# A change to a kernel

A Trainium2 kernel in Tile. Each change is traced through the code before it is run; then its result is given, and at the end why.

## The inputs

From the reference program:

~~~python
kernel_name = 'mk_hybrid_d1_jaxref_r8_bd9ab5'
~~~

The reference program's inputs, by name, type and shape:

~~~text
L0_attn_a_x: float32 [4, 1024, 256]
L0_attn_a_lora_start_indices: int32 [4]
L0_attn_a_Wq: float32 [256, 256]
L0_attn_a_Aq: float32 [4, 16, 256]
L0_attn_a_Bq: float32 [4, 256, 16]
L0_attn_a_Wk: float32 [256, 256]
L0_attn_a_Ak: float32 [4, 16, 256]
L0_attn_a_Bk: float32 [4, 256, 16]
L0_attn_a_Wv: float32 [256, 256]
L0_attn_a_Av: float32 [4, 16, 256]
L0_attn_a_Bv: float32 [4, 256, 16]
L0_attn_a_Wo: float32 [256, 256]
L0_attn_a_Ao: float32 [4, 16, 256]
L0_attn_a_Bo: float32 [4, 256, 16]
L0_attn_b_w_in: float32 [256, 1288]
L0_attn_b_conv_w: float32 [768, 4]
L0_attn_b_conv_b: float32 [768]
L0_attn_b_dt_bias: float32 [8]
L0_attn_b_A_log: float32 [8]
L0_attn_b_D: float32 [8]
L0_attn_b_norm_w: float32 [512]
L0_attn_b_w_out: float32 [512, 256]
L0_ffn_Wr: float32 [256, 4]
L0_ffn_br: float32 [4]
L0_ffn_Wg: float32 [4, 256, 1024]
L0_ffn_Wu: float32 [4, 256, 1024]
L0_ffn_Wd: float32 [4, 1024, 256]
~~~

## The kernel

This version passes the check below. Parts that the changes do not touch are left out, as marked.

~~~python
import math
from contextlib import ExitStack
import numpy as np
import concourse.bass as bass
import concourse.tile as tile
from concourse import mybir
from concourse._compat import with_exitstack
F32 = mybir.dt.float32
F32R = mybir.dt.float32r
I32 = mybir.dt.int32
AF = mybir.ActivationFunctionType
ALU = mybir.AluOpType
AX = mybir.AxisListType
P = 128
NB, SEQ, D = 4, 1024, 256
NBLK = SEQ // P
NH, DK = 16, 16
HG = NH // 4
NLORA, RANK = 4, 16
LR = NLORA * RANK
NE, DFF = 4, 1024
DIN, DST, DCONV, NMH, HD = 512, 128, 4, 8, 64
NCC = (DIN + 2 * DST) // P
EPS = 1e-5
MASKED = -1e30
TB = 512
NTOK = NB * SEQ
W_ROW = 2 * D + 2
FT = 256
NT = NTOK // FT + NE - 1
REG = NTOK + FT
OOB = 1 << 24
def bcast(ap, axis, n):
    a = ap.unsqueeze(axis)
    shape = list(a.shape)
    shape[axis] = n
    return a.to_broadcast(shape)
@with_exitstack
def hybrid_block(ctx: ExitStack, tc: tile.TileContext, t, out: bass.AP):
    nc = tc.nc
    keep = ctx.enter_context(tc.tile_pool(name="keep", bufs=1))
    psum_now = {}
    def psum_pool(name, two, one):
        pool = tc.tile_pool(name=name, bufs=1, space=bass.MemoryType.PSUM)
        psum_now.update(two=two, one=one)
        return pool
    def ps2(name):
        return psum_now["pool"].tile([P, 2, 512], F32, tag="two", name=name, bufs=psum_now["two"])
    def ps1(name):
        return psum_now["pool"].tile([P, 512], F32, tag="one", name=name, bufs=psum_now["one"])
    mats = keep.tile([P, 2, P], F32, tag="mats", name="mats")
    nc.sync.dma_start(mats, t["mats"].rearrange("m p c -> p m c"))
# ... lines 53 to 60 stand in the diff
    nc.gpsimd.dma_start(br, t["br"].partition_broadcast(P))
    def counted(shape, pattern, name, base=0, by_partition=0):
        i = keep.tile([P, *shape], I32, tag=f"{name}_i", name=f"{name}_i")
        nc.gpsimd.iota(i, pattern=pattern, base=base, channel_multiplier=by_partition)
        f = keep.tile([P, *shape], F32, tag=name, name=name)
        nc.vector.tensor_copy(f, i)
        return f
    rank = counted([NE], [[-1, NE]], "rank", base=NE)
    region = counted([NE], [[REG, NE]], "region", base=-1)
    which = counted([NE], [[1, NE]], "which")
    tile_no = counted([NT], [[1, NT]], "tile_no")
    in_tile = counted([NT, FT // P], [[0, NT], [P, FT // P]], "in_tile", by_partition=1)
    token_no = keep.tile([P, NTOK // P], I32, tag="token_no", name="token_no")
    nc.gpsimd.iota(token_no, pattern=[[P, NTOK // P]], base=0, channel_multiplier=1)
    goes_on = keep.tile([P, NE, 4], F32, tag="goes_on", name="goes_on")
    nc.vector.memset(goes_on, 1.0)
    nc.vector.memset(goes_on[:, :, 0:1], 0.0)
    def evacuate(n, dst, src):
        if n % 2:
# ... lines 80 to 85 stand in the diff
        mv = pool.tile([P, n, 2], F32, tag="ln_mv", name=f"mv_{name}", bufs=2)
        rstd = pool.tile([P, n], F32, tag="ln_rstd", name=f"rstd_{name}", bufs=2)
# ... lines 88 to 95 stand in the diff
            )
    def transposed(xln, dst, name):
        for k in range(2):
            pt = ps1(f"xT_{name}_{k}")
            for i in range(4):
                nc.tensor.transpose(pt[:, i * P : (i + 1) * P], xln[:, i, k * P : (k + 1) * P], ident)
            evacuate(k, dst[:, k, :], pt)
    sorted_rows = tc.dram_tile([NE * REG, W_ROW], F32, name="sorted_rows")
    x_mid = tc.dram_tile([NTOK, D], F32, name="x_mid")
    blank = keep.tile([P, W_ROW], F32, tag="blank", name="blank")
    nc.vector.memset(blank, 0.0)
    def clear_ends(cnt, name):
        at = small([NE], "at", name)
        nc.vector.tensor_tensor(at, cnt, region, ALU.add)
        nc.vector.tensor_single_scalar(at, at, 1.0, op=ALU.add)
        at_i = small([NE], "at_i", name, I32)
        nc.vector.tensor_copy(at_i, at)
        for e in range(NE):
            row = nc.scalar.value_load(at_i[0:1, e : e + 1], min_val=0, max_val=NE * REG - FT)
            nc.scalar.dma_start(
                sorted_rows[bass.ds(row, FT), :].rearrange("(i p) w -> p i w", p=P), bcast(blank, 1, FT // P)
            )
# ... lines 118 to 124 stand in the diff
        nc.vector.memset(counts["now"], 0.0)
    def send(rows, tok0, name):
        xln = rows[:, :, 0:D]
        layernorm(keep, rows[:, :, D : 2 * D], xln, f"f{name}")
        xT = small([2, TB], "xT_r", name, bufs=1)
        transposed(xln, xT, f"f{name}")
        pl = ps1(f"route_{name}")
        for i in range(4):
            for k in range(2):
                nc.tensor.matmul(
                    pl[:, i * NE : (i + 1) * NE], xT[:, k, i * P : (i + 1) * P], wr[:, k, :], start=(k == 0), stop=(k == 1)
                )
        lg = small([4, NE], "logits", name)
        chosen = small([4, NE], "chosen", name)
        top = small([4], "top", name)
        nc.vector.tensor_tensor(lg, pl[:, 0 : 4 * NE].rearrange("p (n e) -> p n e", e=NE), bcast(br, 1, 4), ALU.add)
        nc.vector.tensor_reduce(top, lg, axis=AX.X, op=ALU.max)
        nc.vector.tensor_tensor(lg, lg, bcast(top, 2, NE), ALU.subtract)
        nc.vector.tensor_single_scalar(chosen, lg, 0.0, op=ALU.is_ge)
        nc.scalar.activation(lg, lg, AF.Exp)
        nc.vector.tensor_tensor(chosen, chosen, bcast(rank, 1, 4), ALU.mult)
        nc.vector.tensor_reduce(top, chosen, axis=AX.X, op=ALU.max)
        nc.vector.tensor_tensor(chosen, chosen, bcast(top, 2, NE), ALU.is_equal)
        total = small([4], "total", name)
        nc.vector.tensor_reduce(total, lg, axis=AX.X, op=ALU.add)
        nc.vector.reciprocal(rows[:, :, 2 * D], total)
        nc.vector.tensor_copy(rows[:, :, 2 * D + 1].bitcast(I32), token_no[:, tok0 // P : tok0 // P + 4])
        pc = ps1(f"rank_{name}")
# ... lines 153 to 157 left out
        before, now = counts["now"], small([NE], "count", name)
# ... lines 159 to 175 left out
        nc.vector.tensor_tensor(offset, before, region, ALU.add)
        nc.vector.tensor_tensor(place, place, bcast(offset, 1, 4), ALU.add)
        nc.vector.tensor_tensor(place, place, chosen, ALU.mult)
        slot = small([4], "slot", name)
        nc.vector.tensor_reduce(slot, place, axis=AX.X, op=ALU.add)
        slot_i = small([4], "slot_i", name, I32)
        nc.vector.tensor_copy(slot_i, slot)
        for i in range(4):
            nc.gpsimd.indirect_dma_start(
                out=sorted_rows,
                out_offset=bass.IndirectOffsetOnAxis(ap=slot_i[:, i : i + 1], axis=0),
                in_=rows[:, i, :],
                in_offset=None,
            )
    def tile_table(name):
        cnt = counts["now"]
        n_i = small([NE], "n_i", name, I32)
        n_t = small([NE], "n_t", name)
        nc.vector.tensor_single_scalar(n_t, cnt, float(FT - 1), op=ALU.add)
        nc.vector.tensor_copy(n_i, n_t)
        nc.vector.tensor_single_scalar(n_i, n_i, FT.bit_length() - 1, op=ALU.logical_shift_right)
        nc.vector.tensor_copy(n_t, n_i)
        end = small([NE], "end", name)
        nc.vector.tensor_tensor_scan(end, ones[:, 0:NE], n_t, 0.0, op0=ALU.mult, op1=ALU.add)
        first = small([NE], "first", name)
        nc.vector.tensor_tensor(first, end, n_t, ALU.subtract)
        def table(tag):
            return small([NT, NE], tag, name)
        tiles = bcast(tile_no, 2, NE)
        is_in, j, part = table("is_in"), table("j"), table("part")
        nc.vector.tensor_tensor(is_in, tiles, bcast(end, 1, NT), ALU.is_lt)
        nc.vector.tensor_tensor(j, tiles, bcast(first, 1, NT), ALU.subtract)
        nc.vector.tensor_single_scalar(part, j, 0.0, op=ALU.is_ge)
        nc.vector.tensor_tensor(is_in, is_in, part, ALU.mult)
        nc.vector.tensor_single_scalar(j, j, float(FT), op=ALU.mult)
        def summed(value, tag):
            r = small([NT], tag, name)
            nc.vector.tensor_tensor(part, value, is_in, ALU.mult)
            nc.vector.tensor_reduce(r, part, axis=AX.X, op=ALU.add)
            return r
        expert = summed(bcast(which, 1, NT), "expert")
        left = table("left")
        nc.vector.tensor_tensor(left, bcast(cnt, 1, NT), j, ALU.subtract)
        limit = summed(left, "limit")
        nc.vector.tensor_tensor(left, j, bcast(region, 1, NT), ALU.add)
        nc.vector.tensor_single_scalar(left, left, 1.0, op=ALU.add)
        row = summed(left, "row")
        steer = small([2, NT], "steer", name, I32)
        nc.vector.tensor_copy(steer[:, 0, :], expert)
        nc.vector.tensor_copy(steer[:, 1, :], row)
        over = small([NT, FT // P], "over", name)
        nc.vector.tensor_tensor(over, in_tile, bcast(limit, 2, FT // P), ALU.is_ge)
        nc.vector.tensor_single_scalar(over, over, float(OOB), op=ALU.mult)
        over_i = small([NT, FT // P], "over_i", name, I32)
        nc.vector.tensor_copy(over_i, over)
        return steer, over_i
    def ffn_tile(pf, n, steer, over, dst, name):
        def mine(shape, tag, name, dtype=F32, bufs=2):
            return pf.tile([P, *shape], dtype, tag=tag, name=f"{tag}_{name}", bufs=bufs)
        e = nc.sync.value_load(steer[0:1, 0, n : n + 1], min_val=0, max_val=NE - 1)
        row = nc.sync.value_load(steer[0:1, 1, n : n + 1], min_val=0, max_val=NE * REG - FT)
        rows = mine([FT // P, W_ROW], "t_rows", name)
        nc.sync.dma_start(rows, sorted_rows[bass.ds(row, FT), :].rearrange("(i p) w -> p i w", p=P))
        w = {}
        for which in ("Wg", "Wu"):
            w[which] = mine([2, DFF], f"t_{which}", name)
# ... lines 242 to 248 stand in the diff
        pt = ps1(f"xT_{name}").rearrange("p (k i c) -> p k i c", k=2, i=2)
        for i in range(FT // P):
            for k in range(2):
                nc.tensor.transpose(pt[:, k, i, :], rows[:, i, k * P : (k + 1) * P], ident)
        xT = mine([2, FT], "t_xT", name)
        nc.vector.tensor_copy(xT.rearrange("p k (i c) -> p k i c", i=2), pt)
        hs = []
        for q in range(DFF // P // 2):
            gu = ps2(f"gu_{name}_{q}").rearrange("p f (w c) -> p f w c", w=2)
            for i in range(2):
                f = 2 * q + i
                for j, which in enumerate(("Wg", "Wu")):
                    for k in range(2):
# ... lines 262 to 273 stand in the diff
            for f in range(DFF // P):
                nc.tensor.matmul(
                    y[:, i, :],
                    hs[f // 2][:, f % 2, i * P : (i + 1) * P],
                    wd[:, f, :],
                    start=(f == 0),
# ... lines 280 to 286 stand in the diff
                out_offset=bass.IndirectOffsetOnAxis(ap=to[:, i : i + 1], axis=0),
                in_=xo[:, i, :],
                in_offset=None,
                bounds_check=NTOK - 1,
                oob_is_err=False,
            )
    def ffn(pf, dst, name):
        clear_ends(counts["now"], name)
        steer, over = tile_table(name)
        for n in range(NT):
            ffn_tile(pf, n, steer, over, dst, f"{name}_{n}")
    def attention(pa):
        amats = pa.tile([P, P], F32, tag="amats", name="amats")
        nc.scalar.dma_start(amats, t["amats"][0])
        neg_qk = amats
        rope = pa.tile([P, NBLK, 2, DK], F32, tag="rope", name="rope")
        nc.scalar.dma_start(rope, t["rope"].rearrange("(n p) w e -> p n w e", p=P))
        wqkv = pa.tile([P, 2, HG * 192], F32, tag="wqkv", name="wqkv")
        nc.scalar.dma_start(wqkv, t["w_qkv"].rearrange("(k p) o -> p k o", p=P))
        a_qkv = pa.tile([LR, 3, D], F32, tag="a_qkv", name="a_qkv")
        nc.scalar.dma_start(a_qkv, t["a_qkv"])
        bt_qkv = pa.tile([LR, HG, 3, 64], F32, tag="bt_qkv", name="bt_qkv")
        nc.scalar.dma_start(bt_qkv, t["b_qkv"])
        bt_o = pa.tile([LR, D], F32, tag="bt_o", name="bt_o")
# ... lines 311 to 325 left out
        nc.vector.tensor_reduce(ids, below, axis=AX.X, op=ALU.add)
# ... lines 327 to 340 left out
        def merge(b):
# ... lines 342 to 346 left out
            for k in range(2):
                pm = ps2(f"merge_{b}_{k}")
# ... lines 349 to 364 left out
            pm = ps1(f"mergeo_{b}").rearrange("p (k o) -> p k o", k=2)
# ... lines 366 to 372 left out
        def begin(b):
            B = batches[b] = Batch()
            B.weff, B.weffo = merge(b)
            B.xT = pa.tile([P, 2, SEQ], F32, tag="xT", name=f"xT_{b}")
            for g in range(2):
                xln = pa.tile([P, 4, D], F32, tag="x", name=f"x_{b}_{g}", bufs=2)
# ... lines 379 to 381 left out
            B.o = [pa.tile([P, SEQ], F32, tag="o", name=f"o_{b}_{k}", bufs=3) for k in range(2)]
        def finish(b, g):
            B = batches[b]
            rows = new_rows(f"a{b}_{g}")
# ... lines 386 to 388 left out
            for bp in range(2):
                po = ps1(f"po_{b}_{g}_{bp}").rearrange("p (n o) -> p n o", n=2)
                for i in range(2):
                    tok = slice((4 * g + 2 * bp + i) * P, (4 * g + 2 * bp + i + 1) * P)
                    for k in range(2):
                        nc.tensor.matmul(po[:, i, :], B.o[k][:, tok], B.weffo[:, k, :], start=(k == 0), stop=(k == 1))
                xs = rows[:, 2 * bp : 2 * bp + 2, D : 2 * D]
                nc.vector.tensor_tensor(xs, po, xs, ALU.add)
            send(rows, b * SEQ + g * TB, f"a{b}_{g}")
        class Heads:
            def __init__(self, n):
                self.n, self.b, self.c = n, n // HG, n % HG
                self.name = f"{self.b}_{self.c}"
                self.v = vs[n % 3]
                self.q, self.k, self.mneg, self.qtok, self.ktok = {}, {}, {}, {}, {}
                self.mx = None
            def project(self, bp):
                B, name = batches[self.b], f"{self.name}_{bp}"
                blks = slice(2 * bp, 2 * bp + 2)
                pp = ps1(f"qkv_{name}").rearrange("p (n o) -> p n o", n=2)
                for i in range(2):
                    tok = slice((2 * bp + i) * P, (2 * bp + i + 1) * P)
                    for k in range(2):
                        nc.tensor.matmul(
                            pp[:, i, 0:192],
                            B.xT[:, k, tok],
                            B.weff[:, k, self.c * 192 : (self.c + 1) * 192],
                            start=(k == 0),
                            stop=(k == 1),
                        )
                nc.scalar.copy(self.v[:, blks, :, 0:DK], pp[:, :, 128:192].rearrange("p n (j e) -> p n j e", j=4))
                qk = pa.tile([P, 2, 8, DK], F32, tag="qk", name=f"qk_{name}", bufs=2)
                nc.scalar.copy(qk.rearrange("p n j e -> p n (j e)"), pp[:, :, 0:128])
                t1 = pa.tile([P, 2, 8, DK], F32, tag="rope1", name=f"rope1_{name}", bufs=2)
                t2 = pa.tile([P, 2, 8, DK], F32, tag="rope2", name=f"rope2_{name}", bufs=2)
                nc.gpsimd.tensor_tensor(t1, qk, bcast(rope[:, blks, 0, :], 2, 8), ALU.mult)
                qkp = qk.rearrange("p n j (e w) -> p n j e w", w=2)
                t2p = t2.rearrange("p n j (e w) -> p n j e w", w=2)
                sinp = rope[:, blks, 1, :].rearrange("p n (e w) -> p n e w", w=2)
                for w in range(2):
                    nc.gpsimd.tensor_tensor(
                        t2p[:, :, :, :, w], qkp[:, :, :, :, 1 - w], bcast(sinp[:, :, :, w], 2, 8), ALU.mult
                    )
                nc.gpsimd.tensor_tensor(t1, t1, t2, ALU.add)
                tok = {}
                for which, (tag, his, los) in enumerate((("qtok", (0, 3), (1, 2)), ("ktok", (0, 2), (1, 3)))):
                    w = pa.tile([P, 2, 4, 4, DK], F32, tag=tag, name=f"{tag}_{name}", bufs=2)
                    r = t1[:, :, 4 * which : 4 * which + 4, :]
                    for n in range(2):
                        wn = w[:, :, :, his[0] : his[1] + 1 : his[1] - his[0], :]
                        nc.scalar.copy(wn[:, n].bitcast(F32R), bcast(r[:, n], 2, 2))
                    for n in range(2):
                        wn = w[:, :, :, los[0] : los[1] + 1 : los[1] - los[0], :]
                        nc.gpsimd.tensor_tensor(wn[:, n], bcast(r[:, n], 2, 2), bcast(w[:, n, :, 0, :], 2, 2), ALU.subtract)
                    tok[tag] = w
                self.qtok[bp], self.ktok[bp] = tok["qtok"], tok["ktok"]
            def turn(self, half, which, p):
# ... lines 446 to 454 left out
                dst[p, half] = pa.tile([P, 512], F32R, tag=tag, name=f"{tag}_{self.name}_{half}_{p}", bufs=10)
                nc.scalar.copy(dst[p, half], pt)
            def pieces(self):
                for half in range(2):
                    for bp in range(2):
                        yield lambda half=half, bp=bp: self.project(2 * half + bp)
                    for which in range(2):
                        for p in range(2):
                            yield lambda half=half, which=which, p=p: self.turn(half, which, p)
# ... lines 464 to 482 left out
            def negated(self, qt):
# ... lines 484 to 494 left out
                for p in range(2):
                    pt = ps1(f"mneg_{self.name}_{qt}_{p}")
# ... lines 497 to 501 left out
            def exps(self, qt, kc):
                off = max(0, kc * P - qt * 512)
# ... lines 504 to 525 left out
            def weigh(self, qt, kc, off, pes):
                nkc = 4 * (qt + 1)
                if kc == 0:
                    self.acc = psum_now["pool"].tile([P, 512], F32, tag="acc", name=f"acc_{self.name}_{qt}", bufs=1)
# ... lines 530 to 539 left out
            def divide(self, qt):
                B, name, n = batches[self.b], f"{self.name}_{qt}", 2 * self.n + qt
                cols = slice(qt * 512, (qt + 1) * 512)
                raw = pa.tile([P, 512], F32, tag="raw", name=f"raw_{name}", bufs=2)
# ... lines 544 to 556 left out
                if self.c % 2 == 0:
                    B.inv = getattr(B, "inv", {})
                    B.inv[qt] = pa.tile([P, 512], F32, tag="inv", name=f"inv_{name}", bufs=2)
# ... lines 560 to 569 left out
        heads = [Heads(n) for n in range(NB * HG)]
# ... lines 571 to 578 left out
        for piece in heads[0].pieces():
            piece()
        coming = list(heads[1].pieces())
        for u in range(len(first_pass)):
            look(heads[0], u)
            coming[u]()
        late = None
        for n, H in enumerate(heads):
            after = heads[n + 1] if n + 1 < len(heads) else None
            if n + 2 < len(heads) and (n + 2) % HG == 0:
                begin((n + 2) // HG)
            coming = list(heads[n + 2].pieces()) if n + 2 < len(heads) else None
            for u, (qt, kc) in enumerate(second_pass):
                if after:
                    look(after, u)
                off, pes = H.exps(qt, kc)
                if late:
                    late[0].weigh(*late[1:])
                late = (H, qt, kc, off, pes)
                if coming:
                    coming[u]()
                if H.c == 0 and n and u in (3, 7):
                    finish(H.b - 1, u // 4)
        late[0].weigh(*late[1:])
# ... lines 603 to 615 stand in the diff
    nc.sync.dma_start(w_out, t["w_out"].rearrange("(k p) o -> p k o", p=P))
    norm_w = pb.tile([P, DIN // P], F32, tag="norm_w", name="norm_w")
    conv_w = pb.tile([P, NCC, DCONV], F32, tag="conv_w", name="conv_w")
    conv_b = pb.tile([P, NCC], F32, tag="conv_b", name="conv_b")
    heads = pb.tile([P, 3, NMH], F32, tag="heads", name="heads")
    nc.sync.dma_start(conv_w, t["conv_w"].rearrange("(c p) k -> p c k", p=P))
    with nc.allow_non_contiguous_dma(reason="a few per-channel scalars"):
        nc.sync.dma_start(norm_w, t["norm_w"].rearrange("(k p) -> p k", p=P))
# ... lines 624 to 635 stand in the diff
        q = small([4, NMH], "sp_q", name)
        p = small([4, NMH], "sp_p", name)
        nc.vector.tensor_single_scalar(e, dt, -1.0, op=ALU.mult)
        nc.vector.tensor_tensor(e, e, dt, ALU.min)
        nc.scalar.activation(e, e, AF.Exp)
        nc.vector.tensor_single_scalar(s, e, 2.0, op=ALU.add)
        nc.vector.reciprocal(s, s)
        nc.vector.tensor_tensor(s, e, s, ALU.mult)
        nc.vector.tensor_tensor(q, s, s, ALU.mult)
        nc.vector.tensor_single_scalar(p, q, 1.0 / 15.0, op=ALU.mult)
        for n in (13, 11, 9, 7, 5, 3):
            nc.vector.scalar_tensor_tensor(p, p, 1.0 / n, q, op0=ALU.add, op1=ALU.mult)
# ... lines 648 to 817 stand in the diff
    ident = np.eye(P, dtype=np.float32)
    tri = (p[:, None] <= p[None, :]).astype(np.float32)
    neg = np.where(p[None, :] > p[:, None], np.float32(MASKED), np.float32(0.0))
    sel = (p[:, None] == 32 * (p[None, :] // 32) + DK).astype(np.float32)
    inv_freq = np.float32(10000.0) ** (-np.arange(0, DK, 2, dtype=np.float32) / np.float32(DK))
    ang = (np.arange(SEQ, dtype=np.float32)[:, None] * inv_freq[None, :]).astype(np.float64)
    cos, sin = np.cos(ang), np.sin(ang)
    rope = np.stack([np.stack([cos, cos], -1), np.stack([-sin, sin], -1)], 1).reshape(SEQ, 2, DK)
    return {
        "mats": np.stack([ident, tri]),
        "amats": np.stack([neg, neg.T, sel]).astype(np.float32),
# ... lines 829 to 831 left out
def kernel(**inputs):
    import concourse.bacc as bacc
    from concourse.bass_utils import run_bass_kernel_spmd as run
    got = {k: np.asarray(v) for k, v in inputs.items()}
    at, mb, ff = "L0_attn_a_", "L0_attn_b_", "L0_ffn_"
# ... lines 837 to 868 left out
~~~

## The check

Each version is built for the chip and then run in the instruction-level simulator with its race detector on. The run must end, and the outputs must be finite and agree with the reference within bounds. A version can fail by a data race, a semaphore race, a deadlock, NaN or inf, wrong values, a read of memory that it has not written, or a refusal by the build. The simulator fills memory that was never written with NaN and refuses most reads of bytes that still belong to an earlier tile. Tile gives a tile its slot at its first write; tiles of one tag take their slots in the order in which the code first writes them, while other ready work may be reordered; a deadlock over slots is found when the kernel is built.

## Change 1, to the kernel above

~~~diff
--- before.py
+++ after.py
@@ -53,8 +53,6 @@
     ident, tri = mats[:, 0, :], mats[:, 1, :]
     ones = keep.tile([P, P], F32, tag="ones", name="ones")
     nc.vector.memset(ones, 1.0)
-    eps = keep.tile([P, 1], F32, tag="eps", name="eps")
-    nc.vector.memset(eps, EPS)
     wr = keep.tile([P, 2, NE], F32, tag="wr", name="wr")
     br = keep.tile([P, NE], F32, tag="br", name="br")
     nc.gpsimd.dma_start(wr, t["Wr"].rearrange("(k p) e -> p k e", p=P))
@@ -80,6 +78,9 @@
             nc.scalar.copy(dst, src)
         else:
             nc.vector.tensor_copy(dst, src)
+    def silu2(dst, src, t):
+        nc.scalar.activation(t, src, AF.Tanh, scale=0.5)
+        nc.vector.scalar_tensor_tensor(dst, t, 1.0, src, op0=ALU.add, op1=ALU.mult)
     def layernorm(pool, xs, xln, name):
         n = xs.shape[1]
         stats = pool.tile([P, n, 6], F32, tag="ln_stats", name=f"stats_{name}", bufs=2)
@@ -88,8 +89,7 @@
         for i in range(n):
             nc.vector.bn_stats(stats[:, i, :], xs[:, i, :])
             nc.vector.bn_aggr(mv[:, i, :], stats[:, i, :])
-        nc.scalar.activation(rstd, mv[:, :, 1], AF.Sqrt, bias=eps)
-        nc.vector.reciprocal(rstd, rstd)
+        nc.vector.tensor_scalar(rstd, mv[:, :, 1], EPS, -0.5, op0=ALU.add, op1=ALU.pow)
         for i in range(n):
             nc.vector.tensor_scalar(
                 xln[:, i, :], xs[:, i, :], mv[:, i, 0:1], rstd[:, i : i + 1], op0=ALU.subtract, op1=ALU.mult
@@ -118,7 +118,8 @@
     def small(shape, tag, name, dtype=F32, bufs=2):
         return keep.tile([P, *shape], dtype, tag=tag, name=f"{tag}_{name}", bufs=bufs)
     def new_rows(name):
-        return small([4, W_ROW], "rows", name)
+        return rows_from["pool"].tile([P, 4, W_ROW], F32, tag="rows", name=f"rows_{name}", bufs=rows_from["bufs"])
+    rows_from = {}
     counts = {"now": None}
     def reset_counts(name):
         counts["now"] = small([NE], "count", name)
@@ -242,7 +243,7 @@
             nc.sync.dma_start(
                 w[which], t[which].rearrange("e d f -> (e d) f")[bass.ds(e * D, D), :].rearrange("(k p) f -> p k f", p=P)
             )
-        wd = mine([DFF // P, D], "t_Wd", name)
+        wd = mine([DFF // P, D], "t_Wd", name, bufs=1)
         nc.sync.dma_start(
             wd, t["Wd"].rearrange("e f d -> (e f) d")[bass.ds(e * DFF, DFF), :].rearrange("(f p) d -> p f d", p=P)
         )
@@ -262,12 +263,12 @@
                         nc.tensor.matmul(
                             gu[:, i, j, :], w[which][:, k, f * P : (f + 1) * P], xT[:, k, :], start=(k == 0), stop=(k == 1)
                         )
-            h = mine([2, FT], "t_h", f"{name}_{q}", bufs=8)
-            nc.scalar.activation(h, gu[:, :, 0, :], AF.Silu)
-            nc.vector.tensor_tensor(h, gu[:, :, 1, :], h, ALU.mult)
+            h = mine([2, FT], "t_h", f"{name}_{q}", bufs=5)
+            silu2(h, gu[:, :, 0, :], h)
+            nc.vector.scalar_tensor_tensor(h, h, 0.5, gu[:, :, 1, :], op0=ALU.mult, op1=ALU.mult)
             hs.append(h)
         y = ps1(f"y_{name}").rearrange("p (i o) -> p i o", i=2)
-        xo = mine([FT // P, D], "t_out", name)
+        xo = rows[:, :, D : 2 * D]
         to = mine([FT // P], "t_to", name, I32)
         nc.vector.tensor_tensor(to, rows[:, :, 2 * D + 1].bitcast(I32), over[:, n, :], ALU.bitwise_or)
         for i in range(FT // P):
@@ -280,7 +281,7 @@
                     stop=(f == DFF // P - 1),
                 )
             nc.vector.scalar_tensor_tensor(
-                xo[:, i, :], y[:, i, :], rows[:, i, 2 * D : 2 * D + 1], rows[:, i, D : 2 * D], op0=ALU.mult, op1=ALU.add
+                xo[:, i, :], y[:, i, :], rows[:, i, 2 * D : 2 * D + 1], xo[:, i, :], op0=ALU.mult, op1=ALU.add
             )
             nc.gpsimd.indirect_dma_start(
                 out=dst,
@@ -603,13 +604,16 @@
         for g in range(2):
             finish(NB - 1, g)
     reset_counts("f1")
+    rows_from.update(bufs=2)
     with tc.tile_pool(name="attn", bufs=1) as pa, psum_pool("psum_a", 3, 1) as psum_now["pool"]:
+        rows_from["pool"] = pa
         attention(pa)
     psum_now["pool"] = ctx.enter_context(psum_pool("psum_b", 2, 4))
     pf = ctx.enter_context(tc.tile_pool(name="ffn", bufs=1))
     pb = ctx.enter_context(tc.tile_pool(name="phase_b", bufs=1))
-    def work(name):
-        return pb.tile([P, 512], F32, tag="work", name=name, bufs=15)
+    rows_from.update(pool=pb, bufs=1)
+    def work(name, tag, bufs):
+        return pb.tile([P, 512], F32, tag=tag, name=name, bufs=bufs)
     w_in = pb.tile([P, 2, 2 * DIN + 2 * DST + NMH], F32, tag="w_in", name="w_in")
     nc.sync.dma_start(w_in, t["w_in"].rearrange("(k p) o -> p k o", p=P))
     w_out = pb.tile([P, DIN // P, D], F32, tag="w_out", name="w_out")
@@ -624,12 +628,30 @@
         nc.sync.dma_start(conv_b, t["conv_b"].rearrange("(c p) -> p c", p=P))
     for i, name in enumerate(("dt_bias", "A_log", "D")):
         nc.sync.dma_start(heads[:, i, :], t[name].partition_broadcast(P))
+    nc.vector.tensor_single_scalar(conv_w, conv_w, 0.5, op=ALU.mult)
+    nc.vector.tensor_single_scalar(conv_b, conv_b, 0.5, op=ALU.mult)
     dt_bias, skip = heads[:, 0, :], heads[:, 2, :]
-    neg_a = pb.tile([P, NMH], F32, tag="neg_a", name="neg_a")
-    nc.scalar.activation(neg_a, heads[:, 1, :], AF.Exp)
-    nc.vector.tensor_single_scalar(neg_a, neg_a, -1.0, op=ALU.mult)
+    a_of = pb.tile([P, 2, NMH], F32, tag="a_of", name="a_of")
+    nc.scalar.activation(a_of[:, 1, :], heads[:, 1, :], AF.Exp)
+    nc.vector.tensor_single_scalar(a_of[:, 0, :], a_of[:, 1, :], -1.0, op=ALU.mult)
     for k in range(DIN // P):
         nc.vector.tensor_scalar_mul(w_out[:, k, :], w_out[:, k, :], norm_w[:, k : k + 1])
+    own_h = pb.tile([P, NMH], F32, tag="own_h", name="own_h")
+    own_n = pb.tile([P, 4], F32, tag="own_n", name="own_n")
+    nc.vector.tensor_reduce(own_h, ident.rearrange("p (w h) -> p h w", h=NMH), axis=AX.X, op=ALU.add)
+    nc.vector.tensor_reduce(
+        own_n, ident.rearrange("p (w n h) -> p n w h", w=4, n=4), axis=AX.XY, op=ALU.add
+    )
+    by_l = pb.tile([P, NMH, P], F32R, tag="by_l", name="by_l")
+    by_s = pb.tile([P, 4, P], F32R, tag="by_s", name="by_s")
+    nc.vector.tensor_copy(by_l[64:P], bcast(own_h[64:P], 2, P))
+    nc.vector.tensor_copy(by_s[0:64], bcast(own_n[0:64], 2, P))
+    ident_r = pb.tile([P, P], F32R, tag="ident_r", name="ident_r")
+    nc.vector.tensor_copy(ident_r, ident)
+    later = pb.tile([P, P], F32, tag="later", name="later")
+    nc.sync.dma_start(later, t["amats"][1])
+    later_r = pb.tile([P, 4, P], F32R, tag="later_r", name="later_r")
+    nc.vector.tensor_copy(later_r, bcast(later, 1, 4))
     def softplus(dt, name):
         e = small([4, NMH], "sp_e", name)
         s = small([4, NMH], "sp_s", name)
@@ -648,170 +670,216 @@
         nc.vector.scalar_tensor_tensor(p, p, 1.0, s, op0=ALU.add, op1=ALU.mult)
         nc.vector.tensor_single_scalar(dt, dt, 0.0, op=ALU.max)
         nc.vector.scalar_tensor_tensor(dt, p, 2.0, dt, op0=ALU.mult, op1=ALU.add)
-    def mamba_half(b, g, state):
-        name = f"m{b}_{g}"
-        tok0 = b * SEQ + g * TB
-        xs = pb.tile([P, 4, D], F32, tag="xs", name=f"xs_{name}", bufs=2)
-        nc.sync.dma_start(xs, x_mid[tok0 : tok0 + TB, :].rearrange("(n p) d -> p n d", p=P))
-        xln = pb.tile([P, 4, D], F32, tag="xln", name=f"xln_{name}", bufs=2)
-        layernorm(pb, xs, xln, name)
-        xT = pb.tile([P, 2, TB], F32, tag="xT_b", name=f"xT_{name}", bufs=2)
-        transposed(xln, xT, name)
-        nc.gpsimd.tensor_tensor(xs, xs, xln, ALU.add)
-        if g == 0:
-            carry = pb.tile([P, NCC, DCONV - 1], F32, tag="carry", name=f"carry_{b}", bufs=NB)
-            nc.gpsimd.memset(carry, 0.0)
-            carries[b] = carry
-        carry = carries[b]
-        xc = []
-        for cc in range(NCC):
-            pp = ps1(f"xbc_{name}_{cc}")
+    carries, states = [None] * NB, [None] * NB
+    def per_head(w):
+        return w.rearrange("p (h e) -> p h e", h=NMH)
+    class Half:
+        def __init__(self, b, g):
+            self.b, self.g, self.name = b, g, f"m{b}_{g}"
+            self.tok0 = b * SEQ + g * TB
+            self.xc, self.zs, self.m = [], [], {}
+        def load(self):
+            name = self.name
+            self.xs = pb.tile([P, 4, D], F32, tag="xs", name=f"xs_{name}", bufs=2)
+            nc.sync.dma_start(self.xs, x_mid[self.tok0 : self.tok0 + TB, :].rearrange("(n p) d -> p n d", p=P))
+            xln = pb.tile([P, 4, D], F32, tag="xln", name=f"xln_{name}")
+            layernorm(pb, self.xs, xln, name)
+            self.xT = pb.tile([P, 2, TB], F32, tag="xT_b", name=f"xT_{name}")
+            transposed(xln, self.xT, name)
+            nc.gpsimd.tensor_tensor(self.xs, self.xs, xln, ALU.add)
+        def channels(self, cc):
+            name = f"{self.name}_{cc}"
+            if cc == 4 and self.g == 0:
+                carries[self.b] = pb.tile([P, NCC, DCONV - 1], F32, tag="carry", name=f"carry_{self.b}", bufs=NB)
+                nc.gpsimd.memset(carries[self.b], 0.0)
+            carry = carries[self.b]
+            pp = ps1(f"xbc_{name}")
             for k in range(2):
                 nc.tensor.matmul(
-                    pp, w_in[:, k, DIN + cc * P : DIN + (cc + 1) * P], xT[:, k, :], start=(k == 0), stop=(k == 1)
+                    pp, w_in[:, k, DIN + cc * P : DIN + (cc + 1) * P], self.xT[:, k, :], start=(k == 0), stop=(k == 1)
                 )
-            raw = pb.tile([P, DCONV - 1 + TB], F32, tag="xbc", name=f"raw_{name}_{cc}", bufs=2)
+            raw = pb.tile([P, DCONV - 1 + TB], F32, tag="xbc", name=f"raw_{name}", bufs=2)
             nc.gpsimd.tensor_copy(raw[:, 0 : DCONV - 1], carry[:, cc, :])
             nc.scalar.copy(raw[:, DCONV - 1 :], pp)
-            if g == 0:
+            if self.g == 0:
                 nc.gpsimd.tensor_copy(carry[:, cc, :], raw[:, TB:])
-            acc = work(f"xc_{name}_{cc}")
-            nc.vector.tensor_scalar_mul(acc, raw[:, 0:TB], conv_w[:, cc, 0:1])
+            acc = work(f"xc_{name}", "xc", 10)
+            nc.vector.tensor_scalar(
+                acc, raw[:, 0:TB], conv_w[:, cc, 0:1], conv_b[:, cc : cc + 1], op0=ALU.mult, op1=ALU.add
+            )
             for k in range(1, DCONV):
                 nc.vector.scalar_tensor_tensor(
                     acc, raw[:, k : k + TB], conv_w[:, cc, k : k + 1], acc, op0=ALU.mult, op1=ALU.add
                 )
-            nc.scalar.activation(acc, acc, AF.Silu, bias=conv_b[:, cc : cc + 1])
-            xc.append(acc)
-        zs = []
-        dt = small([4, NMH], "dt", name)
-        pd = ps1(f"dt_{name}")
-        for i in range(4):
-            tok = slice(i * P, (i + 1) * P)
-            pz = ps1(f"z_{name}_{i}")
-            for k in range(2):
-                nc.tensor.matmul(pz, xT[:, k, tok], w_in[:, k, 0:DIN], start=(k == 0), stop=(k == 1))
+            nc.scalar.activation(raw[:, 0:TB], acc, AF.Tanh)
+            nc.vector.scalar_tensor_tensor(acc, raw[:, 0:TB], 1.0, acc, op0=ALU.add, op1=ALU.mult)
+            self.xc.append(acc)
+        def gate(self, i):
+            pz = ps1(f"z_{self.name}_{i}")
             for k in range(2):
                 nc.tensor.matmul(
-                    pd[:, i * NMH : (i + 1) * NMH],
-                    xT[:, k, tok],
-                    w_in[:, k, 2 * DIN + 2 * DST :],
-                    start=(k == 0),
-                    stop=(k == 1),
+                    pz, self.xT[:, k, i * P : (i + 1) * P], w_in[:, k, 0:DIN], start=(k == 0), stop=(k == 1)
                 )
-            z = work(f"z_{name}_{i}")
-            nc.scalar.activation(z, pz, AF.Silu)
-            zs.append(z)
-        nc.vector.tensor_tensor(
-            dt, pd[:, 0 : 4 * NMH].rearrange("p (n h) -> p n h", h=NMH), bcast(dt_bias, 1, 4), ALU.add
-        )
-        softplus(dt, name)
-        a = small([4, NMH], "a", name)
-        nc.vector.tensor_tensor(a, dt, bcast(neg_a, 1, 4), ALU.mult)
-        pc = ps1(f"cs_{name}")
-        af = a.rearrange("p n h -> p (n h)")
-        nc.tensor.matmul(pc[:, 0 : 4 * NMH], tri, af, start=True, stop=True)
-        nc.tensor.matmul(pc[:, 4 * NMH : 8 * NMH], ones, af, start=True, stop=True)
-        cs = small([2, 4, NMH], "cs", name)
-        nc.vector.tensor_copy(cs.rearrange("p w n h -> p (w n h)"), pc[:, 0 : 8 * NMH])
-        rest = small([4, NMH], "rest", name)
-        nc.vector.tensor_tensor(rest, cs[:, 1], cs[:, 0], ALU.subtract)
-        nc.scalar.activation(rest, rest, AF.Exp)
-        ecs = small([2, 4, NMH], "ecs", name)
-        nc.scalar.activation(ecs, cs, AF.Exp)
-        sumsq = small([4], "sumsq", name)
-        for i in range(4):
-            last = g == 1 and i == 3
+            z = work(f"z_{self.name}_{i}", "z", 7)
+            silu2(z, pz, z)
+            self.zs.append(z)
+        def steps(self):
+            name = self.name
+            pd = ps1(f"dt_{name}")
+            for i in range(4):
+                for k in range(2):
+                    nc.tensor.matmul(
+                        pd[:, i * NMH : (i + 1) * NMH],
+                        self.xT[:, k, i * P : (i + 1) * P],
+                        w_in[:, k, 2 * DIN + 2 * DST :],
+                        start=(k == 0),
+                        stop=(k == 1),
+                    )
+            self.dt = dt = small([4, NMH], "dt", name)
+            nc.vector.tensor_tensor(
+                dt, pd[:, 0 : 4 * NMH].rearrange("p (n h) -> p n h", h=NMH), bcast(dt_bias, 1, 4), ALU.add
+            )
+            softplus(dt, name)
+            a = pb.tile([P, 4, 4, NMH], F32, tag="a", name=f"a_{name}", bufs=2)
+            for w in range(2):
+                nc.vector.tensor_tensor(
+                    a[:, 2 * w : 2 * w + 2], bcast(dt, 1, 2), bcast(bcast(a_of[:, w, :], 1, 4), 1, 2), ALU.mult
+                )
+            af = a.rearrange("p w n h -> p (w n h)")
+            pc = ps1(f"cs_{name}")
+            nc.tensor.matmul(pc[:, 0:P], af, tri, start=True, stop=True)
+            nc.tensor.matmul(pc[:, P : P + 32], tri, af[:, 0:32], start=True, stop=True)
+            nc.tensor.matmul(pc[:, P + 32 : P + 64], ones, af[:, 0:32], start=True, stop=True)
+            parts = pb.tile([P, P], F32, tag="parts", name=f"parts_{name}", bufs=2)
+            nc.vector.tensor_copy(parts.bitcast(F32R), pc[:, 0:P])
+            for r in (32, 96):
+                rows = slice(r, r + 32)
+                nc.vector.tensor_tensor(parts[rows], pc[rows, 0:P], parts[rows], ALU.subtract)
+            nc.vector.tensor_tensor(by_l[0:64], bcast(parts[0:64], 1, NMH), bcast(own_h[0:64], 2, P), ALU.mult)
+            nc.vector.tensor_tensor(by_s[64:P], bcast(parts[64:P], 1, 4), bcast(own_n[64:P], 2, P), ALU.mult)
+            cs = small([2, 4, NMH], "cs", name)
+            nc.vector.tensor_copy(cs.rearrange("p w n h -> p (w n h)"), pc[:, P : P + 64])
+            self.rest = small([4, NMH], "rest", name)
+            nc.vector.tensor_tensor(self.rest, cs[:, 1], cs[:, 0], ALU.subtract)
+            nc.scalar.activation(self.rest, self.rest, AF.Exp)
+            self.ecs = small([2, 4, NMH], "ecs", name)
+            nc.scalar.activation(self.ecs, cs, AF.Exp)
+            self.sumsq = small([4], "sumsq", name)
+        def front(self):
+            yield self.load
+            for cc in (4, 5, 0, 1, 2, 3):
+                yield lambda cc=cc: self.channels(cc)
+                if cc == 5:
+                    yield lambda: None
+            for i in range(4):
+                yield lambda i=i: self.gate(i)
+            yield self.steps
+        def decays(self, i):
+            n = f"{self.name}_{i}"
             tok = slice(i * P, (i + 1) * P)
-            n = f"{name}_{i}"
-            ms = []
-            for q in range(2):
-                hd = slice(4 * q, 4 * q + 4)
-                au = work(f"au_{n}_{q}").rearrange("p (h l) -> p h l", h=4)
-                nc.gpsimd.tensor_tensor(au, bcast(a[:, i, hd], 2, P), bcast(tri, 1, 4), ALU.mult)
-                pr = ps1(f"csl_{n}_{q}")
-                nc.tensor.matmul(pr, ones, au.rearrange("p h l -> p (h l)"), start=True, stop=True)
-                m = work(f"m_{n}_{q}").rearrange("p (h l) -> p h l", h=4)
-                nc.vector.tensor_tensor(
-                    m, pr.rearrange("p (h l) -> p h l", h=4), bcast(cs[:, 0, i, hd], 2, P), ALU.subtract
-                )
-                nc.vector.tensor_single_scalar(m, m, 0.0, op=ALU.min)
-                nc.scalar.activation(m, m, AF.Exp)
-                ms.append(m)
+            pm = ps2(f"csl_{n}")
+            for h in range(2):
+                nc.tensor.matmul(pm[:, h, :], by_s[:, i, :], by_l[:, 4 * h : 4 * h + 4, :], start=True, stop=False)
+                nc.tensor.matmul(pm[:, h, :], ident_r, later_r, start=False, stop=True)
             pg = ps1(f"g_{n}")
-            nc.tensor.matmul(pg[:, 0:P], xc[4][:, tok], xc[5][:, tok], start=True, stop=True)
-            gm = small([P], "gm", n)
-            nc.vector.tensor_tensor(gm, pg[:, 0:P], tri, ALU.mult)
-            for m in ms:
-                nc.gpsimd.tensor_tensor(m, m, bcast(gm, 1, 4), ALU.mult)
+            nc.tensor.matmul(pg[:, 0:P], self.B[:, tok], self.C[:, tok], start=True, stop=True)
+            m = pb.tile([P, NMH, P], F32, tag="m", name=f"m_{n}", bufs=2)
+            nc.scalar.activation(m.rearrange("p (a h) l -> p a (h l)", a=2), pm, AF.Exp)
+            gm = pb.tile([P, P], F32, tag="gm", name=f"gm_{n}", bufs=2)
+            nc.scalar.copy(gm, pg[:, 0:P])
+            nc.gpsimd.tensor_tensor(m, m, bcast(gm, 1, NMH), ALU.mult)
+            self.m[i] = m
+        def chunk(self, i):
+            n = f"{self.name}_{i}"
+            last = self.g == 1 and i == 3
+            tok = slice(i * P, (i + 1) * P)
+            state, m = states[self.b], self.m[i]
             px = ps1(f"xh_{n}")
             for cc in range(4):
-                nc.tensor.transpose(px[:, cc * P : (cc + 1) * P], xc[cc][:, tok], ident)
-            xh = work(f"xh_{n}")
+                nc.tensor.transpose(px[:, cc * P : (cc + 1) * P], self.xc[2 + cc][:, tok], ident)
+            xh = work(f"xh_{n}", "xh", 2)
             nc.scalar.copy(xh, px)
-            def per_head(w):
-                return w.rearrange("p (h e) -> p h e", h=NMH)
-            xdt = work(f"xdt_{n}")
-            nc.vector.tensor_tensor(per_head(xdt), per_head(px), bcast(dt[:, i, :], 2, HD), ALU.mult)
+            xdt = work(f"xdt_{n}", "xdt", 3)
+            nc.vector.tensor_tensor(per_head(xdt), per_head(px), bcast(self.dt[:, i, :], 2, HD), ALU.mult)
             nc.gpsimd.tensor_tensor(per_head(xh), per_head(xh), bcast(skip, 2, HD), ALU.mult)
-            py = ps1(f"y_{n}")
-            for h in range(NMH):
-                nc.tensor.matmul(
-                    py[:, h * HD : (h + 1) * HD],
-                    ms[h // 4][:, h % 4, :],
-                    xdt[:, h * HD : (h + 1) * HD],
-                    start=True,
-                    stop=True,
-                )
-            y = work(f"yb_{n}")
-            nc.vector.tensor_tensor(y, py, xh, ALU.add)
             if state is not None:
                 po = ps1(f"yo_{n}")
-                nc.tensor.matmul(po, xc[5][:, tok], state, start=True, stop=True)
-                off = work(f"yoff_{n}")
-                nc.vector.tensor_tensor(per_head(off), per_head(po), bcast(ecs[:, 0, i, :], 2, HD), ALU.mult)
-                nc.gpsimd.tensor_tensor(y, y, off, ALU.add)
-            nc.vector.tensor_tensor(zs[i], y, zs[i], ALU.mult)
-            nc.scalar.activation(y, zs[i], AF.Square, accum_out=sumsq[:, i : i + 1])
+                nc.tensor.matmul(po, self.C[:, tok], state, start=True, stop=True)
+                off = work(f"yoff_{n}", "yoff", 1)
+                nc.vector.tensor_tensor(per_head(off), per_head(po), bcast(self.ecs[:, 0, i, :], 2, HD), ALU.mult)
+                nc.gpsimd.tensor_tensor(xh, xh, off, ALU.add)
             if not last:
                 pbt = ps1(f"b_{n}")
-                nc.tensor.transpose(pbt[:, 0:P], xc[4][:, tok], ident)
-                bt = small([P], "bt", n)
+                nc.tensor.transpose(pbt[:, 0:P], self.B[:, tok], ident)
+                bt = pb.tile([P, P], F32, tag="bt", name=f"bt_{n}", bufs=2)
                 nc.scalar.copy(bt, pbt[:, 0:P])
-                nc.gpsimd.tensor_tensor(per_head(xdt), per_head(xdt), bcast(rest[:, i, :], 2, HD), ALU.mult)
+                xdr = work(f"xdr_{n}", "xdr", 1)
+                nc.gpsimd.tensor_tensor(per_head(xdr), per_head(xdt), bcast(self.rest[:, i, :], 2, HD), ALU.mult)
                 pst = ps1(f"st_{n}")
-                nc.tensor.matmul(pst, bt, xdt, start=True, stop=True)
+                nc.tensor.matmul(pst, bt, xdr, start=True, stop=True)
                 new = pb.tile([P, DIN], F32, tag="state", name=f"state_{n}", bufs=NB + 2)
                 if state is None:
                     nc.vector.tensor_copy(new, pst)
                 else:
-                    nc.gpsimd.tensor_tensor(per_head(new), per_head(state), bcast(ecs[:, 1, i, :], 2, HD), ALU.mult)
+                    nc.gpsimd.tensor_tensor(per_head(new), per_head(state), bcast(self.ecs[:, 1, i, :], 2, HD), ALU.mult)
                     nc.vector.tensor_tensor(new, pst, new, ALU.add)
-                state = new
-        rows = new_rows(name)
-        rstd = small([4], "m_rstd", name)
-        nc.scalar.activation(rstd, sumsq, AF.Sqrt, bias=eps, scale=1.0 / DIN)
-        nc.vector.reciprocal(rstd, rstd)
-        for i in range(4):
-            pt = ps1(f"yT_{name}_{i}")
+                states[self.b] = new
+            py = ps1(f"y_{n}")
+            for h in range(NMH):
+                nc.tensor.matmul(
+                    py[:, h * HD : (h + 1) * HD], m[:, h, :], xdt[:, h * HD : (h + 1) * HD], start=True, stop=True
+                )
+            z = self.zs[i]
+            nc.vector.tensor_tensor(xh, py, xh, ALU.add)
+            nc.vector.scalar_tensor_tensor(z, xh, 0.5, z, op0=ALU.mult, op1=ALU.mult)
+            nc.scalar.activation(xh, z, AF.Square, accum_out=self.sumsq[:, i : i + 1])
+        def project(self, i):
+            name = f"{self.name}_{i}"
+            if i == 0:
+                self.rows = new_rows(self.name)
+                self.rstd = small([4], "m_rstd", self.name)
+                nc.vector.tensor_scalar(self.rstd, self.sumsq, 1.0 / DIN, EPS, op0=ALU.mult, op1=ALU.add)
+                nc.vector.tensor_single_scalar(self.rstd, self.rstd, -0.5, op=ALU.pow)
+            pt = ps1(f"yT_{name}")
             for k in range(4):
-                nc.tensor.transpose(pt[:, k * P : (k + 1) * P], zs[i][:, k * P : (k + 1) * P], ident)
-            yT = work(f"yT_{name}_{i}")
+                nc.tensor.transpose(pt[:, k * P : (k + 1) * P], self.zs[i][:, k * P : (k + 1) * P], ident)
+            yT = work(f"yT_{name}", "yT", 2)
             evacuate(i, yT, pt)
-            po = ps1(f"mo_{name}_{i}")
+            po = ps1(f"mo_{name}")
             for k in range(4):
                 nc.tensor.matmul(po[:, 0:D], yT[:, k * P : (k + 1) * P], w_out[:, k, :], start=(k == 0), stop=(k == 3))
             nc.vector.scalar_tensor_tensor(
-                rows[:, i, D : 2 * D], po[:, 0:D], rstd[:, i : i + 1], xs[:, i, :], op0=ALU.mult, op1=ALU.add
+                self.rows[:, i, D : 2 * D], po[:, 0:D], self.rstd[:, i : i + 1], self.xs[:, i, :], op0=ALU.mult, op1=ALU.add
             )
-        send(rows, tok0, name)
-        return state
+            if i == 3:
+                send(self.rows, self.tok0, self.name)
+        @property
+        def B(self):
+            return self.xc[0]
+        @property
+        def C(self):
+            return self.xc[1]
     ffn(pf, x_mid, "f1")
     reset_counts("f2")
-    carries, states = [None] * NB, [None] * NB
-    for g in range(2):
-        for b in range(NB):
-            states[b] = mamba_half(b, g, states[b])
+    halves = [Half(b, g) for g in range(2) for b in range(NB)]
+    for piece in halves[0].front():
+        piece()
+    halves[0].decays(0)
+    for n, H in enumerate(halves):
+        after = halves[n + 1] if n + 1 < len(halves) else None
+        coming = list(after.front()) if after else []
+        for i in range(4):
+            if i < 3:
+                H.decays(i + 1)
+            for piece in coming[4 * i : 4 * i + 4]:
+                piece()
+            if i == 3 and after:
+                after.decays(0)
+            H.chunk(i)
+            if n:
+                halves[n - 1].project(i)
+    for i in range(4):
+        halves[-1].project(i)
     ffn(pf, out.rearrange("b s d -> (b s) d"), "f2")
 def _constants():
     p = np.arange(P)
~~~

### Trace

1. Hunks, in the diff's order.
- `eps` leaves `keep`.
- `silu2` is added: a Tanh on ScalarE, then one VectorE operation.
- `layernorm` replaces Sqrt and reciprocal with add and `pow`.
- `new_rows` takes its pool and `bufs` from `rows_from`.
- The FFN: `t_Wd` goes to `bufs=1` and `t_h` from 8 to 5. `t_out` is replaced by a slice of `rows`.
- Pools: `rows_from` points at `pa` with 2 slots, then at `pb` with 1. `work` takes a tag and a count.
- Phase B constants: halved `conv_w`/`conv_b`, `a_of`, `own_h`, `own_n`, `by_l`, `by_s`, `ident_r`, `later`, `later_r`.
- `mamba_half` becomes `Half`, with front, decays, chunk and project pieces. Tags: `xs` 2, `xln` 1, `xT_b` 1, `xc` 10, `z` 7, `m` 2, PSUM `one` 4 and `two` 2.
- The driver overlaps half n with the front of half n+1 and the projection of half n-1.

2. `eps`: both printed uses are replaced by `EPS` immediates. `op0=ALU.add, op1=ALU.pow` gives (var+eps)^-0.5. `sumsq` gets 1/DIN, then `EPS`, then -0.5. These match the old arithmetic.

3. `silu2`: t = tanh(x/2) and dst = (t+1)x = 2·silu(x). In the FFN, `silu2(h, gu[:, :, 0, :], h)` is followed by a factor 0.5 and the up branch. Each VectorE operation there has one PSUM tensor and one SBUF tensor, so the limit of one PSUM tensor input, given on the Trainium skill's PSUM page, is kept. For the convolution, weights and bias are halved, so `acc` is x/2, and (tanh(x/2)+1)·x/2 is silu(x). The gate's 2·silu meets 0.5 in `chunk`.

4. FFN buffers: `hs` holds four `h` tiles until the `y` matmuls, and five slots cover them. `xo = rows[:, :, D : 2 * D]` is read and written at equal addresses. The gate and token columns lie at 2D and 2D+1, outside the slice. `wd` with one slot only serialises the load behind the earlier tile's matmuls.

5. Does the split decay matrix compute the right thing? In `a`, rows 0..63 of the transposed product are negative and rows 64..127 positive, 32 per (n, h) copy. `pc[:, 0:P]` is the cumulative sum per row. Rows 0..31 and 64..95 of `parts` hold rounded values. Rows 32..63 and 96..127 are overwritten by the remainder.
   - `own_h` is 1 where p%8 == h, and `own_n` where (p//8)%4 == n.
   - For r < 64, `by_s` is `own_n` and `by_l` is `parts`·`own_h`, which gives cs[l]. For r ≥ 64 the roles swap and give -cs[s].
   - `amats[1]` is `neg.T`, so row s, column l is masked for s > l.
   The sum is cs[l]-cs[s] with the mask, as needed. All 128 rows of `by_l` and `by_s` are written before `decays` reads them: half at setup, half in `steps`.

6. PSUM groups: each `pm[:, h, :]` is 512 fp32, one bank, opened with `start=True` and closed before the next. `pc` holds single-matmul groups in disjoint columns, so a clear of bits loses no partial sum. Banks: two `two` tiles of 2 banks plus four `one` tiles make 8.

7. `m` has two slots. At i = 0 `decays(1)` takes the second; at i = 1 `decays(2)` needs `m[0]`, last read in `chunk(0)`, already written in the code. At i = 3 `after.decays(0)` needs `m[2]`, read by `chunk(2)`. This closes.

8. Front pieces by number: load 0, channels 4 and 5 at 1 and 2, an empty one at 3, channels 0..3 at 4..7, gates at 8..11, `steps` at 12. `by_l` and `by_s` are rewritten by `steps` at i = 3, after `H.decays(3)` at i = 2.

9. `xc`: six per half, ten slots. The next half's fifth and sixth tiles need slots freed by `H.chunk(3)`, while they are coded at i = 1. Does that lock? Their `pp` banks are emptied by `nc.scalar.copy(raw[:, DCONV - 1 :], pp)` into the two `xbc` slots, so no PSUM bank stays held. `after.decays(0)` reads only `xc[0]` and `xc[1]`. Other ready work goes on, and the wait ends by itself.

10. `z`: eight tiles for two halves, seven slots. At i = 2 gates 1 to 3 may each hold a `pz` bank while waiting for earlier projections. One `one` bank remains, and `px`, `yo`, `b`, `st`, `y`, `yT`, `mo` can each pass through it singly, since each is emptied to SBUF before the next is needed. No cycle from this tag alone.

11. `xs`: two slots. Who holds them?
   - Before the loop, `halves[0].load` takes the first.
   - Trip n = 0, i = 0: `coming[0]` is `halves[1].load`, which takes the second. There is no projection, since `if n:` is false.
   - Trip n = 1, i = 0: `coming[0]` is `halves[2].load`. Its `nc.sync.dma_start(self.xs, ...)` is the first write of a third `xs` tile.
   The last reads of `halves[0].xs` are in `project`: `self.rstd[:, i : i + 1], self.xs[:, i, :]`. They are coded in trip n = 1 after each `H.chunk(i)`, the last at i = 3. `halves[1].xs` is needed for trip n = 2. So the third load waits for `halves[0].project(3)`.

12. Can `halves[0].project(0..3)` run ahead of that load? The DMA alone could simply be delayed, so the question is whether projection needs something ordered behind it. In `load`, `transposed(xln, self.xT, name)` calls `ps1(f"xT_{name}_{k}")`, tag `one`. Its first write is `nc.tensor.transpose(...)` of `xln`, made by `layernorm` from `self.xs`. That write therefore needs the loaded third `xs`.
    `project` takes `pt = ps1(f"yT_{name}")` and `po = ps1(f"mo_{name}")`, also tag `one`, coded later in the trip. Tiles of one tag are first written in code order, so `yT_m0_0_0` cannot be first written before `xT_m2_0_0`. Other ready work may move, but not within this tag.

13. The cycle: `xT_m2_0_0`'s first write needs `xs_m2_0`; `xs_m2_0` needs the slot of `xs_m0_0`; that slot is released after `halves[0].project(3)`; that needs `yT_m0_0_3` and `mo_m0_0_3` in PSUM tag `one`; those come after `xT_m2_0_0` in the tag. More free banks do not help, because the order blocks, not the count. The `px` of `halves[1].chunk(0)` is behind it too. No other route empties `xs`: half 0 reads it nowhere after `project`, and nothing copies it elsewhere.

14. Remaining places: `rows` in `pb` with one slot is taken at `project(0)` and released by the scatters of `send`, before the next half's `project(0)`; this closes. `states` has six slots and `carry` four for four batches. The space total cannot be formed from the printed lines: `work` grows from 15 to 26 tiles of 2 KiB, against cuts in `rows`, `t_Wd`, `t_h`, `t_out`, `xln` and `xT_b`.

15. Weighing: arithmetic, operand rules and initialisation close. The one fault is the wait of step 13, which does not depend on timing and is met in the third half's load. The forecast is that the build finds a deadlock over slots, between `xs` with two slots and the PSUM tag `one`. The unformed space total is the main other possibility.

Verdict before the run: it deadlocks (chance of passing: 7 in 100).

### Result

The version deadlocked.

~~~text
DeadlockException: Deadlock detected!
Tile xs_m2_0_13371 (needed by I-13372, InstDMACopy from kernel.py::684) is waiting for a slot of tag 'xs' of pool 'phase_b' (bufs=2); all of that tag's slots are held by xs_m0_0_12761, xs_m1_0_12981.
Tile z_m1_0_3_13215 (needed by I-13216, InstActivation from kernel.py::82) is waiting for a slot of tag 'z' of pool 'phase_b' (bufs=7); all of that tag's slots are held by z_m0_0_0_12883, z_m0_0_1_12889, z_m0_0_2_12895, z_m0_0_3_12901, z_m1_0_0_13197, z_m1_0_1_13203, z_m1_0_2_13209.
Tile raw_m2_0_0_13498 (needed by I-13499, InstTensorCopy from kernel.py::702) is waiting for a slot of tag 'xbc' of pool 'phase_b' (bufs=2); all of that tag's slots are held by raw_m2_0_4_13409, raw_m2_0_5_13423.
Tile m_m1_0_2_13490 (needed by I-13491, InstActivation from kernel.py::787) is waiting for a slot of tag 'm' of pool 'phase_b' (bufs=2); all of that tag's slots are held by m_m1_0_0_13316, m_m1_0_1_13366.
If the tiles on a line above must be live at the same time, raise bufs= for their tag or give some of them another tag.
  line 933, in kernel: with tile.TileContext(nc) as tc:
~~~

## Trying a fix

Step 13 found this fault. In the message, xs_m2_0 waits for xs_m0_0 and xs_m1_0, which hold both slots. The z, xbc and m waits stand behind that cycle. Projecting half n-1 before the load of half n+1 closes it without a third 4 KiB tile.

~~~diff
--- before.py
+++ after.py
@@ -869,4 +869,7 @@
         after = halves[n + 1] if n + 1 < len(halves) else None
         coming = list(after.front()) if after else []
+        if n:
+            for i in range(4):
+                halves[n - 1].project(i)
         for i in range(4):
             if i < 3:
@@ -877,6 +880,4 @@
                 after.decays(0)
             H.chunk(i)
-            if n:
-                halves[n - 1].project(i)
     for i in range(4):
         halves[-1].project(i)
~~~

All four projections of half n-1 now precede the third xs load and its PSUM transposes, so xs needs two slots. Only the fourth gate of a front waits for z, and its release opens the next trip, leaving three one banks. Arithmetic and buffer sizes stay unchanged. The remaining risks are the unformed SBUF total, a fault hidden by the deadlock, and left-out lines of send. Chance of passing: 84 in 100.

The patched version was refused by the build.

~~~text
DOES NOT COMPILE: (TensorScalarPtr: I-191)Source Kernel "kernel:"File "kernel.py",line 92 [INTERNAL_ERROR] [NCC_IXCG864] ISA check failed
 6# 0x0000558AA720B59B in bin/walrus_driver
[cut]
~~~

### A second try, on top of the first

The run shows that the slot deadlock is gone; a fault that it hid now shows. `[NCC_IXCG864] ISA check failed` names TensorScalarPtr I-191 at line 92. By the diff's numbering, line 92 is `nc.vector.tensor_scalar(rstd, mv[:, :, 1], EPS, -0.5, op0=ALU.add, op1=ALU.pow)`, added by change 1. The backtrace is cut and names no field, so `pow` is the likely refused part, with the two immediates the other suspect. The earlier code built with Sqrt and reciprocal and held neither form in its printed lines. The repair supplies (var+EPS)^-0.5 in forms already accepted: one immediate per VectorE operation, then Sqrt and reciprocal. `project` has the same `pow` after another pair of immediates, so both places change. Adding EPS on VectorE needs no restored `eps` tile.

~~~diff
--- before.py
+++ after.py
@@ -90,5 +90,7 @@
             nc.vector.bn_stats(stats[:, i, :], xs[:, i, :])
             nc.vector.bn_aggr(mv[:, i, :], stats[:, i, :])
-        nc.vector.tensor_scalar(rstd, mv[:, :, 1], EPS, -0.5, op0=ALU.add, op1=ALU.pow)
+        nc.vector.tensor_single_scalar(rstd, mv[:, :, 1], EPS, op=ALU.add)
+        nc.scalar.activation(rstd, rstd, AF.Sqrt)
+        nc.vector.reciprocal(rstd, rstd)
         for i in range(n):
             nc.vector.tensor_scalar(
@@ -839,6 +841,8 @@
                 self.rows = new_rows(self.name)
                 self.rstd = small([4], "m_rstd", self.name)
-                nc.vector.tensor_scalar(self.rstd, self.sumsq, 1.0 / DIN, EPS, op0=ALU.mult, op1=ALU.add)
-                nc.vector.tensor_single_scalar(self.rstd, self.rstd, -0.5, op=ALU.pow)
+                nc.vector.tensor_single_scalar(self.rstd, self.sumsq, 1.0 / DIN, op=ALU.mult)
+                nc.vector.tensor_single_scalar(self.rstd, self.rstd, EPS, op=ALU.add)
+                nc.scalar.activation(self.rstd, self.rstd, AF.Sqrt)
+                nc.vector.reciprocal(self.rstd, self.rstd)
             pt = ps1(f"yT_{name}")
             for k in range(4):
~~~

Both `pow` uses and both pairs of immediates disappear, leaving operations of kinds that the passing kernel already used. The result stays (var+EPS)^-0.5, and no tile or slot is added. Code generation stopped at an early instruction, so a later refusal, such as one on the F32R operands, could still appear. The simulator has not yet judged races or values in the new `Half` code. These weigh moderately against passing. Chance of passing: 77 in 100.

The patched version passed the check.

The passing run confirms both parts together: the reordered projections cure the slot cycle, and the `rstd` rewrite cures the refusal; the patched version was not run on a chip. `pow` and the paired immediates beside it went in one patch, and the `project` hunk is not proven alone. Given up are the projections interleaved with `H.chunk(i)` and the Sqrt-free `rstd`. Seven `z` slots sufficed.

## Why change 1 failed

Two rules decide the case. The first is Tile's settled behaviour: first writes within one tag follow code order, and a full tag waits for a release. When a prefetch must wait for a slot, no tile that depends on it may therefore come, in a shared tag, before a tile that the work freeing this slot needs. Before the change, `mamba_half` read `xs` for the last time before the next call loaded another, so two slots were enough.

The second rule comes from the build: each operation and operand form must pass the ISA check, even where its arithmetic is right. Step 2 compared only the arithmetic of `op0=ALU.add, op1=ALU.pow`. The earlier Sqrt and reciprocal had passed that check. The deadlock arose while instructions were being ordered, so code generation never reached the refused line until the order was mended.

On a chip. The build stops while the instructions are being ordered, so no program exists and nothing reaches a chip.

The trace in hindsight. Steps 11 to 13 decided the deadlock: the third `xs` load coded before `halves[0].project(3)`, then the order of tag `one` closing the loop. Step 15's "arithmetic, operand rules and initialisation close" and "The one fault" are contradicted by the refusal at line 92, which step 2 passed over. Step 10's eight tiles against seven slots recounts correctly; in the patched version seven slots pass. Step 14's 15 to 26 tiles recounts too, and its open space total did not stop the patched version. The values of steps 3 to 5 agreed with the reference in that run; the `pow` of step 2 was replaced before any value was checked.

To carry over. When a loop is software-pipelined over halves, list for each tag which earlier piece releases the slot that a prefetch needs, and check that this piece does not need a tile that is coded later, in any shared tag, than a tile depending on the prefetch. Check each new operation form for acceptance by the build as well as for its arithmetic.
